# A change to a kernel

A Trainium2 kernel in raw Bass. Each change is traced through the code before it is run; then its result is given, and at the end why.

## The inputs

From the reference program:

~~~python
kernel_name = 'mk_hybrid_d1_jaxref_r8_379b2b'
~~~

The reference program's inputs, by name, type and shape:

~~~text
L0_attn_a_x: float32 [4, 512, 128]
L0_attn_a_Wq: float32 [128, 128]
L0_attn_a_Wk: float32 [128, 128]
L0_attn_a_Wv: float32 [128, 128]
L0_attn_a_Wo: float32 [128, 128]
L0_attn_a_bo: float32 [128]
L0_attn_b_A: float32 [256, 16]
L0_attn_b_Bm: float32 [256, 16]
L0_attn_b_Cm: float32 [16, 256]
L0_attn_b_Dv: float32 [256]
L0_attn_b_W_dt: float32 [256, 1]
L0_attn_b_conv_w: float32 [256, 1, 3]
L0_attn_b_W_in: float32 [512, 128]
L0_attn_b_W_out: float32 [128, 256]
L0_ffn_Wg: float32 [8, 128]
L0_ffn_bg: float32 [8]
L0_ffn_bias: float32 [8]
L0_ffn_W1: float32 [8, 512, 128]
L0_ffn_b1: float32 [8, 512]
L0_ffn_W2: float32 [8, 128, 512]
L0_ffn_b2: float32 [8, 128]
L0_ffn_Ws1: float32 [512, 128]
L0_ffn_bs1: float32 [512]
L0_ffn_Ws2: float32 [128, 512]
L0_ffn_bs2: float32 [128]
~~~

## The kernel

This version passes the check below. Parts that the changes do not touch are left out, as marked.

~~~python
from contextlib import ExitStack
import numpy as np
import concourse.bass as bass
from concourse import mybir
ALU = mybir.AluOpType
ACT = mybir.ActivationFunctionType
AX = mybir.AxisListType
F32 = mybir.dt.float32
F16 = mybir.dt.float16
I32 = mybir.dt.int32
BF16 = mybir.dt.bfloat16
P = 128
D = 128
B = 4
L = 512
TT = L // P
# ... lines 17 to 23 stand in the diff
C = F // P
N = 16
# ... lines 26 to 31 left out
HP = H // 2
PAIRS = B * HP
QUADS = PAIRS // 2
MAX_UNITS = ((0, 1), (2,), (3,))
# ... lines 36 to 43 stand in the diff
HALVES = ((0, 3), (1, 2))
Q = 4
PIECES = 8
PIECE = X * F // PIECES
PRODUCTS = [(0, 0), (1, 0), (0, 1)]
ORDER = [E] + list(range(E))
GATE_PAD = 16
# ... lines 51 to 63 stand in the diff
TOP = 2.0 ** 14
EXPONENT = 0x7F800000
TINY = 2.0 ** -60
RING = 3
# ... lines 68 to 100 left out
GROUPS = (0, 4, 13, 26, NT)
EXPERTS = (0, 13, 26, NT)
IN_RANGE = "a tile's expert is a count of at most E, its rows lie below E + 1 lists"
BIAS_ROWS = 3 * E * C
# ... lines 105 to 114 left out
NEAR = 2
# ... lines 116 to 125 left out
NORMS = 8
# ... lines 127 to 185 left out
def count_of(unit):
    return HOMES[unit][1]
# ... lines 188 to 194 stand in the diff
        def sem(name):
            return ctx.enter_context(nc.semaphore(name))
        ps = ctx.enter_context(nc.psum_tensor("ps", [P, 8, 512], F32))
# ... lines 198 to 213 left out
        neg_eye = sb("neg_eye", [P, 2, P], BF16)
        mask_qk = sb("mask_qk", [P, 2, P], BF16)
        mask_kq = sb("mask_kq", [P, 2, P], BF16)
        ones = sb("ones", [2, P])
        minus_half = sb("minus_half", [P, TT])
# ... lines 219 to 221 left out
        x_all = sb("x_all", [P, B, TT, D])
# ... lines 223 to 239 left out
        rope_c = sb("rope_c", [P, TT, 2 * D])
        rope_s = sb("rope_s", [P, TT, 2 * D])
        q_words = sb("q_words", [P, 4096])
        k_words = sb("k_words", [P, 2048])
        parts = q_words[:, 0:1536].bitcast(BF16).rearrange("p (n k l) -> p n k l", n=PARTS, k=2)
        qk_rows = q_words[:, 1536:3584].rearrange("p (k s l) -> p k s l", k=2, s=2)
        cos, sin = (k_words[:, L * i:L * (i + 1)] for i in range(2))
        max_words = sb("max_words", [P, 2, 2, TT])
        max_rows = sb("max_rows", [4 * TT, 2, P], BF16)
        v_flat = sb("v_tok", [P, 2 * TT * HP * VS + VW])
        v_tok = v_flat[:, 0:2 * TT * HP * VS].rearrange("p (a t g w) -> p a t g w", a=2, t=TT, g=HP)
        fold = sb("fold", [P, Q * VW])
        heads_arena = sb("heads_arena", [P, 8192])
        kT, q1T = (heads_arena[:, 4096 * i:4096 * (i + 1)].bitcast(BF16).rearrange("p (b a l) -> p b a l", b=2, a=HP)
                   for i in range(2))
        probs = sb("probs", [P, 2, 2, PROBS])
        weighed = sb("weighed", [P, L])
        rec = sb("rec", [P, TT, Q])
        att = sb("att", [P, TT, D])
        attT = sb("attT", [P, L])
# ... lines 260 to 281 left out
        tops = sb("tops", [P, 4])
        bounds = sb("bounds", [P, 4])
# ... lines 284 to 291 left out
        def part(t, at, shape, dt=F32):
# ... lines 293 to 298 left out
        which = part(weighed, 7 * NT, [NT, C], BF16)
# ... lines 300 to 329 left out
        decay, step = (q_words[0:N, 3072 + L * i:3072 + L * (i + 1)] for i in range(2))
# ... lines 331 to 348 left out
        slot_free = [sem(f"slot_free{s}") for s in range(RING)]
        x_loaded = [sem(f"x_loaded{b}") for b in range(B)]
        consts_in = sem("consts_in")
        ident_in = sem("ident_in")
        ffn_in = sem("ffn_in")
        scan_in = sem("scan_in")
        pads_set = sem("pads_set")
# ... lines 356 to 360 left out
        tops_found = sem("tops_found")
        bounds_ready = sem("bounds_ready")
# ... lines 363 to 365 left out
        var_ready = sem("var_ready")
        rstd_ready = sem("rstd_ready")
        xna_ready = sem("xna_ready")
        ident16_ready = sem("ident16_ready")
# ... lines 370 to 376 stand in the diff
        max_copied = sem("max_copied")
        max_placed = [sem(f"max_placed{i}") for i in range(2)]
# ... lines 379 to 387 left out
        zeroed = sem("zeroed")
# ... lines 389 to 423 left out
        far_combined = sem("far_combined")
        xnT_ready = sem("xnT_ready")
# ... lines 426 to 434 stand in the diff
        scan_loads = [(a_mat, a_in), (bm, bm_in), (cm, cm_in), (wdt, wdt_in), (conv, conv_in),
                      ]
        fills = []
        for r in range(FFNS):
            fills += [(r, i, i * B * L + j * FILL_ROWS * P, FILL_ROWS * P) for i in range(E) for j in range(B * L // (FILL_ROWS * P))]
            fills += [(r, i, E * B * L + (i - E) * P, P) for i in range(E, FILLS)]
# ... lines 441 to 463 left out
        def slot_of(unit):
            return TURN[unit] % RING
        def bank(unit, k=0):
            return 2 * slot_of(unit) + k
        def filled(unit):
            return TURN[unit] // RING + 1
        def half_bank(n):
            return ps[:, Q2_BANK, (n % 2) * (L // 2):(n % 2 + 1) * (L // 2)].bitcast(BF16)
        @block.sync
        def _(sp):
# ... lines 474 to 529 stand in the diff
            sp.dma_start(b1e, b1e_in).then_inc(late_in, 16)
            sp.dma_start(dv_rows, dv_in).then_inc(late_in, 16)
            def tiles(r):
# ... lines 533 to 536 left out
                def weights_from(s):
                    end = min([g for g in GROUPS if g > s])
                    weights_at.extend(numbers(weight_row[0:1, s:end], E * P))
                def rows_from(s):
                    end = min([g for g in GROUPS if g > s])
# ... lines 542 to 562 left out
                for b in range(B):
                    sp.wait_ge(scattered[b], 16 * 2 * TT * (r + 1))
# ... lines 565 to 575 left out
                for q in range(YT):
                    sp.wait_ge(y_stored[q], 16 * len(range(q, (r + 1) * NT, YT)))
                for m in range(NEAR * TT):
# ... lines 579 to 584 stand in the diff
                sp.dma_start(out_dram[m // TT][:, m % TT], x_all[:, m // TT, m % TT]).then_inc(out_stored, 16)
            sp.wait_ge(out_stored, 16 * B * TT)
        @block.gpsimd
        def _(pool):
            def inverse_root(n):
                pool.wait_ge(var_ready, n + 1)
# ... lines 591 to 597 stand in the diff
            nc.gpsimd.memset(ones[:], 1.0)
            nc.gpsimd.memset(route[:], 1.0)
            nc.gpsimd.memset(score[:], -1.0)
# ... lines 601 to 607 stand in the diff
                                        ALU.add).then_inc(bias_added, 1)
            steps = [0]
            def link(ins):
# ... lines 611 to 649 stand in the diff
                norms[0] += 1
            def root_and_shift(n):
                inverse_root(n)
# ... lines 653 to 657 left out
            def combine(b):
                for t in range(TT):
                    pool.wait_ge(gathered[b * TT + t], 16)
                at = 2 * (b - NEAR)
# ... lines 662 to 667 left out
            def bias_table():
                pool.wait_ge(scales_ready, 1)
                pool.wait_ge(late_in, 80)
                rows = slice(0, BIAS_ROWS)
                scaled, rest = (bias_tmp[rows, i * P:(i + 1) * P] for i in range(2))
                high, low = bias_parts[rows, 0, :], bias_parts[rows, 1, :]
# ... lines 674 to 683 left out
            def split_rows(r, b):
# ... lines 685 to 690 left out
                high, low = (xrow_of(r, b)[:, :, k * D:(k + 1) * D] for k in range(2))
                link(nc.gpsimd.tensor_copy(high, xf_of(r, b)))
                nc.gpsimd.tensor_tensor(low, xf_of(r, b), high, ALU.subtract).then_inc(rows_ready, 1)
            def scatter(r, b):
# ... lines 695 to 700 left out
                for t in range(TT):
                    for k in range(2):
# ... lines 703 to 705 left out
                        nc.gpsimd.indirect_dma_start(rows_dram[r].ap(), bass.IndirectOffsetOnAxis(ap=idx[:, r, b, t, k:k + 1], axis=0),
                                                     xrow_words_of(r, b)[:, t, :].bitcast(I32), None).then_inc(scattered[b], 16)
            def tiles(r):
                def store(s):
# ... lines 710 to 713 left out
                    nc.gpsimd.indirect_dma_start(y_dram.ap(), bass.IndirectOffsetOnAxis(ap=goes_to[:, n % AT_GO:n % AT_GO + 1], axis=0),
# ... lines 715 to 718 left out
                next_root()
# ... lines 720 to 726 stand in the diff
            for b in range(1, B):
# ... lines 728 to 738 left out
            root_and_shift(last_norm)
# ... lines 740 to 745 stand in the diff
            root_and_shift(last_norm + 2)
# ... lines 747 to 753 left out
        def _(act):
# ... lines 755 to 767 stand in the diff
                    act.wait_ge(pv_made, n - 1)
                size = sum(L - P * j for j in PROB_UNITS[u])
                nc.scalar.activation(probs[:, n % 2, :, PROB_AT[u]:PROB_AT[u] + size], ps[:, of:of + 2, 0:size],
                                     ACT.Exp).then_inc(slot_free[slot_of(("T", n, u))], 1)
            def take_weighed(g):
                act.wait_ge(pv_made, 2 * g + 2)
                nc.scalar.copy(weighed[:], ps[:, PV_BANK, :]).then_inc(weighed_ready, 1)
            def pre_tokens(a):
                of = take(("xn", a))
                nc.scalar.copy(xnT[:], ps[:, of, :]).then_inc(slot_free[slot_of(("xn", a))], 1)
# ... lines 778 to 790 stand in the diff
                of = take(("v", a))
                for q in range(2):
                    ins = nc.scalar.copy(v_tok[:, a % 2, :, :, 2 * VW * q:2 * VW * q + HD].rearrange("p t (g h) d -> p (t g) h d", h=2),
                                         ps[:, of, :].rearrange("p (g q h d) -> p q g h d", q=2, h=2, d=HD)[:, q])
                ins.then_inc(slot_free[slot_of(("v", a))], 1)
            def post_tokens(a):
                of = take(("at", a))
                nc.scalar.copy(attT[:], ps[:, of, :]).then_inc(slot_free[slot_of(("at", a))], 1)
            def take_high_weights(k, piece):
                raw, parts, scale = ((w1_raw, w1, up_scale), (w2_raw, w2, down_scale))[k]
                if k == 0 and piece == 0:
# ... lines 802 to 815 stand in the diff
                if n >= 2 and n % 2 == 0:
# ... lines 817 to 821 left out
                if n in XN_IN:
                    pre_tokens(XN_IN[n])
                if n in Q_IN:
                    pre_queries(Q_IN[n])
                if n in K_IN:
# ... lines 827 to 834 stand in the diff
            def scan_constants():
                of = take2(("wa",))
                nc.scalar.copy(wa[:], ps[0:N, of, 0:1]).then_inc(bank_free[of], 1)
                of = take2(("sw",))
                nc.scalar.copy(step_w[:], ps[:, of, 0:STEP_AT + N]).then_inc(bank_free[of], 1)
            def tokens_T(b):
# ... lines 841 to 843 left out
                nc.scalar.copy(xnT2[:, b % 2, :], ps[:, of, :]).then_inc(bank_free[of], 1)
            def tokens_T_high(b):
                of = take2(("gx", 1, b))
                act.wait_ge(x16_ready, B + b - 1)
                nc.scalar.copy(xnT2[:, b % 2, :], ps[:, of, :]).then_inc(xnT_ready, 1)
# ... lines 849 to 852 left out
            def apply(n, src, to, ready):
                act.wait_ge(shift_ready, n - 2 * B + 1)
                for t in range(TT):
                    nc.scalar.activation(to[:, t, :], src[:, t, :], ACT.Identity, bias=shift[:, n % NORMS, t:t + 1],
                                         scale=rstd[:, n % NORMS, t:t + 1]).then_inc(ready, 1)
# ... lines 858 to 1030 left out
        def _(pe):
# ... lines 1032 to 1037 left out
            def pre_tokens(a):
                to = give(("xn", a))
                for t in range(TT):
                    pe.wait_ge(xna_ready, a * TT + t + 1)
                    mm = pe.transpose(ps[:, to, t * P:(t + 1) * P], xn[:, t, :], ident[:])
                mm.then_inc(slot_full[slot_of(("xn", a))], 1)
            def pre_rows(a, name):
                to = give((name, a))
                read_by(("xn", a))
                at = 2 * D * ("q", "k").index(name)
                for i in range(2):
                    mm = pe.matmul(ps[:, to + i, :], wqkv[:, at + i * D:at + (i + 1) * D], xnT[:], start=True, stop=True)
                mm.then_inc(slot_full[slot_of((name, a))], 1)
            def pre_values(a):
# ... lines 1052 to 1055 left out
                mm.then_inc(slot_full[slot_of(("v", a))], 1)
            def scores(n, u):
# ... lines 1058 to 1064 stand in the diff
                    for h in range(2):
                        rows = slice(W2 * h, W2 * h + MAX_AT)
                        pe.matmul(ps[:, to + h, o:o + keys], q1T[rows, a % 2, p, t * P:(t + 1) * P],
                                  kT[rows, a % 2, p, 0:keys], start=True, stop=False)
                    for r in range(2):
                        for h in range(2):
                            rows = slice(W2 * h, W2 * h + W2)
# ... lines 1072 to 1074 left out
                mm.then_inc(slot_full[slot_of(("S", n, u))], 1)
# ... lines 1076 to 1080 left out
                             ident16[:]).then_inc(max_turned, 1)
            def scores_T(n, u):
# ... lines 1083 to 1089 stand in the diff
                    for h in range(2):
                        rows = slice(W2 * h, W2 * h + MAX_AT + 2)
                        pe.matmul(ps[:, to + h, o:o + size], kT[rows, a % 2, p, j * P:(j + 1) * P],
                                  q1T[rows, a % 2, p, j * P:L], start=True, stop=False)
                    for r in range(2):
                        for h in range(2):
                            rows = slice(W2 * h, W2 * h + W2)
# ... lines 1097 to 1099 left out
                mm.then_inc(slot_full[slot_of(("T", n, u))], 1)
            def weigh_values(n):
# ... lines 1102 to 1109 left out
                at = {j: PROB_AT[u] + sum(L - P * i for i in PROB_UNITS[u] if i < j) for u in range(3) for j in PROB_UNITS[u]}
# ... lines 1111 to 1132 left out
            def project(a):
# ... lines 1134 to 1137 left out
                mm.then_inc(slot_full[slot_of(("wo", a))], 1)
            def warm_up(products):
                zeros = weighed[:].bitcast(BF16)
                for _ in range(products):
                    pe.matmul(ps[:, Q2_BANK, :], zeros[:, 0:P], zeros[:, 0:L], start=True, stop=True, skip_group_check=True)
            pe.wait_ge(warm_ready, 1)
            warm_up(4)
            pe.wait_ge(x_loaded[0], 16)
            warm_up(3)
            pe.wait_ge(ident_in, 16)
# ... lines 1148 to 1165 stand in the diff
                for u in range(3):
                    scores(n, u)
            turn_max(0)
            for n in range(PAIRS):
                a, p = divmod(n, HP)
                ahead = n + 2 < PAIRS
# ... lines 1172 to 1210 left out
            def full(unit, mm):
                mm.then_inc(bank_full[bank_of(unit)], 1)
# ... lines 1213 to 1507 left out
        def _(dve):
# ... lines 1509 to 1515 left out
            pre_link = Links(pre_step)
            core_link = Links(core_step)
            post_link = Links(post_step)
            def take(unit):
                dve.wait_ge(slot_full[slot_of(unit)], filled(unit))
                return bank(unit)
            measured = [0]
            def norm_stats(src, link, scale=1.0, of_tiles=False, minus=False):
                at = measured[0] % NORMS
                measured[0] += 1
                if not of_tiles:
                    for t in range(TT):
                        ins = nc.vector.bn_stats(stats[:, t, :], src[:, t, :])
                    link(ins)
                mean_e, sq_e, mean_o, sq_o = (stats[:, :, i] for i in (1, 2, 4, 5))
                nc.vector.tensor_tensor(mean_sum[:], mean_e, mean_o, ALU.add)
                nc.vector.tensor_tensor(mean_dif[:], mean_e, mean_o, ALU.subtract)
                link(nc.vector.scalar_tensor_tensor(sq_sum[:], sq_e, D * EPS, sq_o, ALU.add, ALU.add))
                nc.vector.tensor_scalar(mean[:, at], mean_sum[:], -0.5 if minus else 0.5, None, ALU.mult)
                link(nc.vector.scalar_tensor_tensor(mean_dif[:], mean_dif[:], 0.25 / scale ** 2, mean_dif[:], ALU.mult, ALU.mult))
                nc.vector.scalar_tensor_tensor(var_eps[:, at], sq_sum[:], 1.0 / (D * scale ** 2), mean_dif[:], ALU.mult,
                                               ALU.add).then_inc(var_ready, 1)
            def norm_apply(n, src, to, ready):
                dve.wait_ge(rstd_ready, n + 1)
# ... lines 1540 to 1560 stand in the diff
                for t in MAX_UNITS[u]:
                    keys = P * (t + 1)
# ... lines 1563 to 1565 left out
                ins.then_inc(slot_free[slot_of(("S", n, u))], 1)
            def split_max(n):
                for u in range(3):
                    dve.wait_ge(slot_free[slot_of(("S", n, u))], filled(("S", n, u)))
                halves = max_words[:, n % 2].bitcast(BF16).rearrange("p h (t w) -> p h t w", w=2)
                nc.vector.tensor_tensor(halves[:, :, :, 0], max_words[:, n % 2], halves[:, :, :, 1], ALU.subtract).then_inc(split_done, 1)
# ... lines 1572 to 1578 stand in the diff
                of = take(("w", g))
                if q == 0 and a >= 1:
                    dve.wait_ge(slot_full[slot_of(("at", a - 1))], filled(("at", a - 1)))
                sums = ps[:, of, 0:TT * Q * VW].rearrange("p (t h w) -> p t h w", t=TT, h=Q)
                core_link(nc.vector.reciprocal(rec[:], sums[:, :, :, HD]))
                nc.vector.tensor_tensor(att[:, :, Q * q * HD:Q * (q + 1) * HD].rearrange("p t (h d) -> p t h d", h=Q),
                                        sums[:, :, :, 0:HD], rec[:].unsqueeze(3).broadcast_to([P, TT, Q, HD]),
                                        ALU.mult).then_inc(slot_free[slot_of(("w", g))], 1)
            def attention_post(a):
                of = take(("wo", a))
                dve.wait_ge(bias_added, a + 1)
                nc.vector.tensor_tensor(x_all[:, a].rearrange("p t d -> p (t d)"), ps[:, of, :],
                                        x_all[:, a].rearrange("p t d -> p (t d)"),
                                        ALU.add).then_inc(slot_free[slot_of(("wo", a))], 1)
# ... lines 1593 to 1608 left out
            def take_low_weights(k, piece):
                raw, parts, scale = ((w1_raw, w1, up_scale), (w2_raw, w2, down_scale))[k]
                raw, high, low = (piece_of(t, piece) for t in (raw, parts[:, 0], parts[:, 1]))
                dve.wait_ge(high_ready, k * PIECES + piece + 1)
                nc.vector.scalar_tensor_tensor(low, raw, scale[:], high, ALU.mult,
                                               ALU.subtract).then_inc(low_ready, 1)
# ... lines 1615 to 1639 left out
            def next_apply(src, to, ready):
                norm_apply(norms[0], src, to, ready)
                norms[0] += 1
            def tokens(b):
# ... lines 1644 to 1657 stand in the diff
                row_max(0, u)
            split_max(0)
# ... lines 1660 to 1664 left out
            for n in range(PAIRS):
# ... lines 1666 to 1677 left out
                if n in XN_IN:
# ... lines 1679 to 1698 stand in the diff
            for b in range(B - 1):
                tokens(b)
            def tokens_split(b):
                dve.wait_ge(bank_free[bank_of(("gx", 0, b))], count_of(("gx", 0, b)))
                high, low = (x16T4[:, b, v, :] for v in range(2))
                post_link(nc.vector.tensor_copy(high, xnT2[:, b % 2, :]))
                nc.vector.tensor_tensor(low, xnT2[:, b % 2, :], high, ALU.subtract).then_inc(x16_ready, 1)
            def tokens_low(b):
                dve.wait_ge(bank_free[bank_of(("gx", 1, b))], count_of(("gx", 1, b)))
                nc.vector.tensor_tensor(x16T[:, b % 2, 1, :], xnT2[:, b % 2, :], x16T[:, b % 2, 0, :], ALU.subtract).then_inc(x16_ready, 1)
# ... lines 1709 to 1728 left out
            def last_rows_low():
                dve.wait_ge(last_high_ready, 1)
                high, low = (xrow_of(1, B - 1)[:, :, v * D:(v + 1) * D] for v in range(2))
                nc.vector.tensor_tensor(low, xf_of(1, B - 1), high, ALU.subtract).then_inc(last_rows_ready, 1)
            def place(r, b):
                g = r * B + b
                if b == 0:
                    post_link(nc.vector.tensor_copy(filled_rows[:], grids[:, BASE_AT:BASE_AT + E]))
                of = take2(("gr", r, b))
                earlier = ps[:, of, 0:(TT + 1) * E].rearrange("p (t e) -> p t e", e=E)
                post_link(nc.vector.tensor_tensor(rows_of[:], earlier[:, 0:TT], filled_rows[:].unsqueeze(1).broadcast_to([P, TT, E]),
                                                  ALU.add))
                nc.vector.tensor_tensor(filled_rows[:], earlier[:, TT], filled_rows[:], ALU.add).then_inc(bank_free[of], 1)
                post_link(nc.vector.tensor_tensor(rows_of[:], rows_of[:], sel[:], ALU.mult))
                nc.vector.tensor_reduce(two_rows[:, :, 1], rows_of[:], AX.X, ALU.max)
                post_link(nc.vector.tensor_reduce(row_sum[:], rows_of[:], AX.X, ALU.add))
                post_link(nc.vector.tensor_tensor(two_rows[:, :, 0], row_sum[:], two_rows[:, :, 1], ALU.subtract))
                if r == 1 and b >= 2:
                    dve.wait_ge(scattered[b - 2], 16 * 2 * TT * 2)
                nc.vector.tensor_copy(xrow_words_of(r, b)[:, :, D], two_rows[:, :, 1])
                nc.vector.tensor_copy(xrow_words_of(r, b)[:, :, D + 1], grids[:, TOK_AT + b * TT:TOK_AT + (b + 1) * TT])
                nc.vector.tensor_copy(idx[:, r, b], two_rows[:]).then_inc(idx_ready, 1)
                post_link(nc.vector.tensor_tensor(of_row[:], rows_of[:].unsqueeze(2).broadcast_to([P, TT, 2, E]),
                                                  two_rows[:].unsqueeze(3).broadcast_to([P, TT, 2, E]), ALU.is_equal))
                post_link(nc.vector.tensor_tensor(of_row[:], of_row[:], route[:, :, 0:E].unsqueeze(2).broadcast_to([P, TT, 2, E]),
                                                  ALU.mult))
                post_link(nc.vector.tensor_reduce(wts_raw[:], of_row[:], AX.X, ALU.add))
                post_link(nc.vector.tensor_scalar(wts[:, r, b], wts_raw[:], down_back[:], None, ALU.mult))
# ... lines 1757 to 1856 left out
            def scan_conv(b):
                for c in range(2):
                    dve.wait_ge(centre_ready, b * 2 + c + 1)
                    ins = nc.vector.scalar_tensor_tensor(xcv[:, b % 2, c, 1:L], ps[:, bank_of(("xc", b, c)), 0:L - 1], conv[:, c, 0:1],
                                                         xcv[:, b % 2, c, 1:L], ALU.mult, ALU.add)
                post_link(ins)
                for c in range(2):
                    of = bank_of(("xc", b, c))
                    ins = nc.vector.scalar_tensor_tensor(xcv[:, b % 2, c, 0:L - 1], ps[:, of, 1:L], conv[:, c, 2:3],
# ... lines 1866 to 1968 left out
def shape_constants():
    inv_freq = (1.0 / np.float32(10000.0) ** (np.arange(0, HD, 2, dtype=np.float32) / np.float32(HD))).astype(np.float32)
    ang = np.arange(L, dtype=np.float32)[:, None] * inv_freq[None, :]
    cos = np.repeat(np.cos(ang), 2, axis=-1)
    sin = np.repeat(np.sin(ang), 2, axis=-1) * np.where(np.arange(HD) % 2 == 0, -1.0, 1.0)
    def table(a):
        return np.tile(np.repeat(a.T, HP, 0), (2, 1)).astype(np.float32)
    def halves(a):
        return np.tile(a.reshape(2, W2, P).transpose(1, 0, 2), (2, 1, 1)).astype(mybir.dt.np(BF16))
    later = np.arange(P)[None, :] > np.arange(P)[:, None]
    rows = np.arange(P)
# ... lines 1980 to 1989 left out
    for i in range(FILLS):
        grids[:, FILL_AT + D + 2 * i] = ROWS
        grids[:, FILL_AT + D + 2 * i + 1] = 2 + P * i + rows
    return {
        "grids": grids, "counts": np.stack([later, np.ones((P, P))], 1).astype(mybir.dt.np(BF16)),
        "cos": table(cos), "sin": table(sin),
        "fold": np.tile(np.eye(Q * VW, dtype=np.float32).reshape(2, 2, VW, Q * VW).transpose(1, 0, 2, 3).reshape(Q * VW, Q * VW), (2, 1)),
# ... lines 1997 to 2003 stand in the diff
    swapped = rows[:, np.arange(HD) ^ 1]
    return rows.ravel(), swapped.ravel()
def kernel(**inputs):
# ... lines 2007 to 2013 left out
    arrays = {
# ... lines 2015 to 2034 left out
        "b1e": np.tile(a["L0_ffn_b1"].reshape(E * C, P), (3, 1)),
# ... lines 2036 to 2047 left out
~~~

## The check

Each version is built for the chip and then run in the instruction-level simulator with its race detector on. The run must end, and the outputs must be finite and agree with the reference within bounds. A version can fail by a data race, a semaphore race, a deadlock, NaN or inf, wrong values, a read of memory that it has not written, or a refusal by the build. The simulator fills memory that was never written with NaN and refuses most reads of bytes that still belong to an earlier tile.

## Change 1, to the kernel above

~~~diff
--- before.py
+++ after.py
@@ -17,7 +17,7 @@
 H = 16
 HD = D // H
 W2 = 64
-MAX_AT = 6 * HD
+MAX_AT = W2 - 2
 E = 8
 X = E + 1
 F = 512
@@ -36,8 +36,8 @@
 PROB_UNITS = ((0,), (1,), (2, 3))
 PROB_AT = (0, L, 2 * L - P)
 PROBS = sum(L - P * j for j in range(TT))
-STATS_IN = {0: 3, 1: 11}
-TOPS_TO = [0, 2, 5, 8, 11, 14, 15] + [16] * (PAIRS - 6)
+STATS_IN = {0: 2, 7: 3}
+TOPS_TO = [0, 0, 0, 2, 5, 8, 11, 14, 15] + [16] * (PAIRS - 8)
 OW = 32
 VW = 16
 VS = 2 * VW + HD + 1
@@ -51,13 +51,14 @@
 Q_SLOTS = ((0, 2, 4), (1, 3), (5,))
 K_SLOTS = ((0, 3, 5), (1, 2), (4,))
 PARTS = len(Q_SLOTS)
-PLACINGS = 4 * 6
-XN_IN = {0: 1, 6: 2, 14: 3}
-Q_IN = {1: 1, 7: 2, 15: 3}
-K_IN = {1: 1, 8: 2, 16: 3}
-V_IN = {2: 1, 9: 2, 17: 3}
-SLOTS_IN = {4: (1, 0), 5: (1, 1), 6: (1, 2), 12: (2, 0), 13: (2, 1), 14: (2, 2), 20: (3, 0), 21: (3, 1), 22: (3, 2)}
+PLACINGS = [(part, k, slot) for part in range(PARTS) for k in range(2) for slot in (Q_SLOTS, K_SLOTS)[k][part]]
+XN_IN = {0: 1, 2: 2, 10: 3}
+Q_IN = {0: 1, 3: 2, 11: 3}
+K_IN = {1: 1, 4: 2, 12: 3}
+V_IN = {1: 1, 9: 2, 17: 3}
+SLOTS_IN = {4: (1, 0, 6), 5: (1, 6, 12), **{8 * b - 6 + i: (b, 3 * i, 3 * i + 3) for b in (2, 3) for i in range(4)}}
 FILL_ROWS = 4
+EARLY_FILLS = 2 * PAIRS - len(SLOTS_IN)
 FFN_LINKS = 7
 SCAN_LINKS = 9
 X_SCALE = 2.0 ** 12
@@ -188,7 +189,7 @@
 def hybrid_block_kernel(nc, x_in, wqkv_in, wo_in, bo_in, w1_in, b1_in, w2_in, b2_in, wg_in, gate_rows_in,
                         a_in, bm_in, cm_in, dv_in, wdt_in, conv_in, win_in, win_rows_in, wout_in, b1e_in, grids_in,
                         counts_in,
-                        cos_in, sin_in, fold_in, ident_dram, neg_eye_in, mask_qk_in, mask_kq_in, minus_in, out):
+                        cos_in, sin_in, fold_in, ident_dram, neg_eye_in, mask_qk_in, mask_kq_in, out):
     with ExitStack() as ctx:
         def sb(name, shape, dt=F32):
             return ctx.enter_context(nc.sbuf_tensor(name, shape, dt))
@@ -370,7 +371,11 @@
         warm_ready = sem("warm_ready")
         wqkv_in_place = sem("wqkv_in_place")
         q_parts = sem("q_parts")
-        k_parts = sem("k_parts")
+        first_k_parts = sem("first_k_parts")
+        first_step = sem("first_step")
+        parts_ready = sem("parts_ready")
+        heads_set = sem("heads_set")
+        tables_in = sem("tables_in")
         placed = sem("placed")
         split_done = sem("split_done")
         max_turned = sem("max_turned")
@@ -426,9 +431,7 @@
         out_stored = sem("out_stored")
         x_dram = x_in.rearrange("b (t p) d -> b p t d", p=P)
         out_dram = out.rearrange("b (t p) d -> b p t d", p=P)
-        minus_rows = minus_in.unsqueeze(1).broadcast_to([2, 2 * HP, L])
-        attn_loads = [(cos, cos_in), (sin, sin_in), (kT[MAX_AT:MAX_AT + 2].rearrange("p b a l -> p (b a) l"), minus_rows),
-                      (kT[W2 + MAX_AT:W2 + MAX_AT + 2].rearrange("p b a l -> p (b a) l"), minus_rows), (fold, fold_in), (neg_eye, neg_eye_in), (mask_qk, mask_qk_in),
+        attn_loads = [(fold, fold_in), (neg_eye, neg_eye_in), (mask_qk, mask_qk_in),
                       (mask_kq, mask_kq_in), (wo, wo_in), (bo, bo_in)]
         ffn_loads = [(wg, wg_in), (gate_rows, gate_rows_in), (w1_raw, w1_in),
                      (b1, b1_in), (w2_raw, w2_in), (b2, b2_in), (grids, grids_in), (counts, counts_in)]
@@ -474,56 +477,56 @@
             sp.dma_start(x_all[:, 0], x_dram[0]).then_inc(x_loaded[0], 16)
             sp.dma_start(ident[:], ident_dram).then_inc(ident_in, 16)
             sp.dma_start(wqkv[:], wqkv_in).then_inc(wqkv_in_place, 16)
+            sp.dma_start(cos, cos_in).then_inc(tables_in, 16)
+            sp.dma_start(sin, sin_in).then_inc(tables_in, 16)
+            sp.dma_start(x_all[:, 1], x_dram[1]).then_inc(x_loaded[1], 16)
             for dst, src in attn_loads:
                 sp.dma_start(whole(dst), src).then_inc(consts_in, 16)
-            sp.dma_start(x_all[:, 1], x_dram[1]).then_inc(x_loaded[1], 16)
-            def place(b, k, part, slot):
-                to = (q1T, kT)[k]
-                for h in range(2):
-                    at = W2 * h + HD * slot
-                    sp.dma_start(to[at:at + HD, b % 2], parts[W2 * h:W2 * h + W2, part, k, :]).then_inc(placed, 16)
-            for part in range(PARTS):
+            def place(b, part, k, slot):
+                sp.dma_start((q1T, kT)[k][slot::HD, b % 2], parts[:, part, k, :]).then_inc(placed, 16)
+            sp.wait_ge(heads_set, 2)
+            for k in range(2):
+                sp.wait_ge((q_parts, first_k_parts)[k], 1)
+                for slot in (Q_SLOTS, K_SLOTS)[k][0]:
+                    place(0, 0, k, slot)
+            for part in range(1, PARTS):
                 sp.wait_ge(q_parts, part + 1)
                 for slot in Q_SLOTS[part]:
-                    place(0, 0, part, slot)
+                    place(0, part, 0, slot)
             for b in (2, 3):
                 sp.dma_start(x_all[:, b], x_dram[b]).then_inc(x_loaded[b], 16)
             for dst, src in scan_loads:
                 sp.dma_start(whole(dst), src).then_inc(scan_in, 16)
-            sp.wait_ge(ffn_in, 16 * len(ffn_loads))
             def place_max(n):
                 a, p = divmod(n, HP)
                 sp.wait_ge(max_copied, n + 1)
-                for h in range(2):
-                    for w in range(2):
-                        at, of = W2 * h + MAX_AT + w, 2 * TT * h + w
-                        sp.dma_start(q1T[at:at + 1, a % 2, p, :].rearrange("w (t k) -> w t k", t=TT),
-                                     max_rows[of:of + 2 * TT - 1:2, n % 2, :].unsqueeze(1)).then_inc(max_placed[n % 2], 16)
+                for w in range(2):
+                    sp.dma_start(q1T[MAX_AT + w::W2, a % 2, p, :].rearrange("h (t k) -> h t k", t=TT),
+                                 max_rows[w::2, n % 2, :]).then_inc(max_placed[n % 2], 16)
             def fill(r, i, start, rows):
                 of = grids[:, FILL_AT + 2 * i:FILL_AT + 2 * i + ROW // 2].bitcast(I32)
                 sp.dma_start(rows_dram[r].ap()[start:start + rows, :].rearrange("(n p) d -> p n d", p=P),
                              of.unsqueeze(1).broadcast_to([P, rows // P, ROW // 2])).then_inc(zeroed, 16)
-            def place_third(b, third):
-                placings = [(part, k, slot) for part in range(PARTS) for k in range(2) for slot in (Q_SLOTS, K_SLOTS)[k][part]]
-                for part, k, slot in placings[4 * third:4 * third + 4]:
-                    sp.wait_ge(k_parts, PARTS * b + part + 1)
-                    place(b, k, part, slot)
+            def place_some(b, start, end):
+                sp.wait_ge(heads_set, 4)
+                for part, k, slot in PLACINGS[start:end]:
+                    sp.wait_ge(parts_ready, PARTS * (b - 1) + part + 1)
+                    place(b, part, k, slot)
             of_parts = weights_dram.ap().rearrange("(x p) (w f) -> p w x f", p=P, w=2)
+            sp.wait_ge(ffn_in, 16 * len(ffn_loads))
             filled_to = 0
             for n in range(PAIRS):
                 place_max(n)
                 if n in SLOTS_IN:
-                    place_third(*SLOTS_IN[n])
-                elif n >= 1:
-                    for r, i, start, rows in fills[filled_to:filled_to + FILL_ROWS]:
-                        fill(r, i, start, rows)
-                    filled_to += FILL_ROWS
-            for r, i, start, rows in fills[filled_to:]:
-                fill(r, i, start, rows)
+                    place_some(*SLOTS_IN[n])
+                for r, i, start, rows in fills[filled_to:filled_to + (1 if n in SLOTS_IN else 2)]:
+                    fill(r, i, start, rows)
+                filled_to += 1 if n in SLOTS_IN else 2
+            assert filled_to == EARLY_FILLS
             sp.wait_ge(low_ready, PIECES)
             for w in range(2):
                 sp.dma_start(of_parts[:, w], w1[:, w]).then_inc(weights_stored, 16)
-            sp.wait_ge(k_parts, PARTS * B)
+            sp.wait_ge(parts_ready, PARTS * (B - 1))
             sp.dma_start(win, win_in).then_inc(late_in, 16)
             sp.dma_start(win_rows, win_rows_in).then_inc(late_in, 16)
             sp.dma_start(wout, wout_in).then_inc(late_in, 16)
@@ -579,6 +582,8 @@
                     sp.dma_start(yg[:, m // TT, m % TT], y_dram.ap()[SPARE + 2 * P * m:SPARE + 2 * P * (m + 1), :].rearrange("(p k) d -> p k d", k=2)
                                  ).then_inc(gathered[m], 16)
             tiles(0)
+            for r, i, start, rows in fills[EARLY_FILLS:]:
+                fill(r, i, start, rows)
             tiles(1)
             for m in range(1, B * TT, 2):
                 sp.wait_ge(combined, NEAR * TT + m + 1)
@@ -591,7 +596,10 @@
                 nc.gpsimd.tensor_tensor(rstd[:, n % NORMS], var_eps[:, n % NORMS], minus_half[:], ALU.pow).then_inc(rstd_ready, 1)
             nc.gpsimd.memset(minus_half[:], -0.5).then_inc(pads_set, 1)
             nc.gpsimd.memset(v_flat[:], 0.0).then_inc(pads_set, 1)
+            nc.gpsimd.memset(kT[:, 0].rearrange("p a l -> p (a l)"), -1.0).then_inc(heads_set, 1)
             pool.wait_ge(pads_set, 2)
+            inverse_root(0)
+            pool.wait_ge(xna_ready, TT)
             nc.gpsimd.memset(v_tok[:, :, :, :, HD:HD + 1], 1.0)
             nc.gpsimd.memset(v_tok[:, :, :, :, 2 * VW + HD:2 * VW + HD + 1], 1.0).then_inc(pads_set, 1)
             nc.gpsimd.memset(bias_rows[:].bitcast(I32), 0)
@@ -601,7 +609,6 @@
             nc.gpsimd.memset(taken[:], -1.0)
             nc.gpsimd.memset(step_inner[:, :, 0:STEP_AT], 0.0)
             nc.gpsimd.memset(step_inner[:, :, STEP_AT:], 1.0 / ED).then_inc(pads_set, 1)
-            inverse_root(0)
             def add_bias(a):
                 pool.wait_ge(xna_ready, (a + 1) * TT)
                 nc.gpsimd.tensor_tensor(x_all[:, a], x_all[:, a], bo[:].unsqueeze(1).broadcast_to([P, TT, D]),
@@ -611,39 +618,41 @@
                 steps[0] += 1
                 ins.then_inc(pool_step, 1)
                 pool.wait_ge(pool_step, steps[0])
-            def rope(a, of):
-                pool.wait_ge(slot_free[slot_of(("k", a))], filled(("k", a)))
-                many = of.stop - of.start
-                plain, swapped = (qk_rows[:, of, i, :] for i in range(2))
-                x, rest = (t.rearrange("p t d -> p (t d)").rearrange("p (k l) -> p k l", k=2)[:, of] for t in (rope_c[:], rope_s[:]))
-                high, middle, low = (parts[:, i, of, :] for i in range(PARTS))
-                if a >= 1:
-                    pool.wait_ge(slot_free[slot_of(("q", a))], filled(("q", a)))
-                nc.gpsimd.tensor_tensor(x, plain, cos.unsqueeze(1).broadcast_to([P, many, L]), ALU.mult)
-                link(nc.gpsimd.tensor_tensor(rest, swapped, sin.unsqueeze(1).broadcast_to([P, many, L]), ALU.mult))
+            def rope(a):
+                for name in ("q", "k"):
+                    pool.wait_ge(slot_free[slot_of((name, a))], filled((name, a)))
+                plain, swapped = (qk_rows[:, :, i, :] for i in range(2))
+                x, rest = (t.rearrange("p t d -> p (t d)").rearrange("p (k l) -> p k l", k=2) for t in (rope_c[:], rope_s[:]))
+                high, middle, low = (parts[:, i] for i in range(PARTS))
+                done = PARTS * (a - 1)
+                nc.gpsimd.tensor_tensor(x, plain, cos.unsqueeze(1).broadcast_to([P, 2, L]), ALU.mult)
+                link(nc.gpsimd.tensor_tensor(rest, swapped, sin.unsqueeze(1).broadcast_to([P, 2, L]), ALU.mult))
                 link(nc.gpsimd.tensor_tensor(x, x, rest, ALU.add))
-                if a >= 1:
-                    pool.wait_ge(placed, 16 * PLACINGS * a)
-                nc.gpsimd.tensor_copy(high, x).then_inc(k_parts, 1)
-                pool.wait_ge(k_parts, PARTS * a + 1)
+                pool.wait_ge(placed, 16 * len(PLACINGS) * a)
+                nc.gpsimd.tensor_copy(high, x).then_inc(parts_ready, 1)
+                pool.wait_ge(parts_ready, done + 1)
                 link(nc.gpsimd.tensor_tensor(rest, x, high, ALU.subtract))
-                nc.gpsimd.tensor_copy(middle, rest).then_inc(k_parts, 1)
-                pool.wait_ge(k_parts, PARTS * a + 2)
-                nc.gpsimd.tensor_tensor(low, rest, middle, ALU.subtract).then_inc(k_parts, 1)
-                pool.wait_ge(k_parts, PARTS * a + 3)
+                nc.gpsimd.tensor_copy(middle, rest).then_inc(parts_ready, 1)
+                pool.wait_ge(parts_ready, done + 2)
+                nc.gpsimd.tensor_tensor(low, rest, middle, ALU.subtract).then_inc(parts_ready, 1)
+                pool.wait_ge(parts_ready, done + 3)
+            pool.wait_ge(q_parts, PARTS)
+            pool.wait_ge(first_k_parts, PARTS)
+            inverse_root(1)
+            nc.gpsimd.memset(kT[:, 1].rearrange("p a l -> p (a l)"), -1.0).then_inc(heads_set, 1)
+            nc.gpsimd.memset(q1T[:, 1].rearrange("p a l -> p (a l)").bitcast(I32), 0).then_inc(heads_set, 1)
             pool.wait_ge(consts_in, 16 * len(attn_loads))
-            rope(0, slice(1, 2))
             add_bias(0)
-            inverse_root(1)
-            for a in range(1, B):
-                add_bias(a)
-                rope(a, slice(0, 2))
-                if a + 1 < B:
-                    inverse_root(a + 1)
-                if a == 1:
-                    pool.wait_ge(tops_found, 1)
-                    nc.gpsimd.partition_all_reduce(bounds[:, 0:3], tops[:, 0:3], P,
-                                                   bass.bass_isa.ReduceOp.max).then_inc(bounds_ready, 1)
+            inverse_root(2)
+            add_bias(1)
+            rope(1)
+            add_bias(2)
+            rope(2)
+            inverse_root(3)
+            pool.wait_ge(tops_found, 1)
+            nc.gpsimd.partition_all_reduce(bounds[:, 0:3], tops[:, 0:3], P, bass.bass_isa.ReduceOp.max).then_inc(bounds_ready, 1)
+            add_bias(3)
+            rope(3)
             norms = [B]
             def next_root():
                 inverse_root(norms[0])
@@ -720,7 +729,7 @@
             for b in range(B - 1):
                 split_rows(0, b)
             bias_table()
-            pool.wait_ge(zeroed, 16 * len(fills))
+            pool.wait_ge(zeroed, 16 * EARLY_FILLS)
             next_root()
             scatter(0, 0)
             split_rows(0, 3)
@@ -740,6 +749,7 @@
             split_rows(1, 0)
             residual(2)
             root_and_shift(last_norm + 1)
+            pool.wait_ge(zeroed, 16 * len(fills))
             scatter(1, 0)
             split_rows(1, 1)
             residual(3)
@@ -755,13 +765,19 @@
             def take(unit):
                 act.wait_ge(slot_full[slot_of(unit)], filled(unit))
                 return bank(unit)
-            def place_first_keys():
-                for part in range(PARTS):
-                    act.wait_ge(k_parts, part + 1)
+            def cast(of, part):
+                nc.scalar.copy(parts[:, part, of, :], (rope_c, rope_s)[part][:].rearrange("p t d -> p (t d)")[:, of * L:(of + 1) * L]
+                               ).then_inc((q_parts, first_k_parts)[of], 1)
+            def first_parts():
+                for part in range(2):
+                    for of in range(2):
+                        act.wait_ge(first_step, 2 * part + of + 1)
+                        cast(of, part)
+                act.wait_ge(heads_set, 2)
+                for part in range(1, PARTS):
+                    act.wait_ge(first_k_parts, part + 1)
                     for slot in K_SLOTS[part]:
-                        for h in range(2):
-                            at = W2 * h + HD * slot
-                            nc.scalar.dma_start(kT[at:at + HD, 0], parts[W2 * h:W2 * h + W2, part, 1, :]).then_inc(placed, 16)
+                        nc.scalar.dma_start(kT[slot::HD, 0], parts[:, part, 1, :]).then_inc(placed, 16)
             def exps(n, u):
                 of = take(("T", n, u))
                 if u == 0 and n >= 2:
@@ -778,13 +794,13 @@
             def pre_queries(a):
                 of = take(("q", a))
                 if a >= 2:
-                    act.wait_ge(k_parts, PARTS * a)
+                    act.wait_ge(parts_ready, PARTS * (a - 1))
                 nc.scalar.activation(qk_rows[:, 0].rearrange("p s l -> p (s l)"), ps[:, of:of + 2, :].rearrange("p a l -> p (a l)"),
                                      ACT.Identity, scale=1.0 / HD).then_inc(slot_free[slot_of(("q", a))], 1)
             def pre_keys(a):
                 of = take(("k", a))
-                if a >= 1:
-                    act.wait_ge(k_parts, PARTS * a)
+                if a >= 2:
+                    act.wait_ge(parts_ready, PARTS * (a - 1))
                 nc.scalar.copy(qk_rows[:, 1].rearrange("p s l -> p (s l)"),
                                ps[:, of:of + 2, :].rearrange("p a l -> p (a l)")).then_inc(slot_free[slot_of(("k", a))], 1)
             def pre_values(a):
@@ -802,14 +818,14 @@
                     act.wait_ge(scales_ready, 1)
                 raw, high = piece_of(raw, piece), piece_of(parts[:, 0], piece)
                 nc.scalar.activation(high, raw, ACT.Identity, scale=scale[:]).then_inc(high_ready, 1)
-            act.wait_ge(x_loaded[0], 16)
+            act.wait_ge(warm_ready, 1)
+            nc.scalar.activation(attT[:, 0:1], weighed[:, 0:1], ACT.Exp)
+            pre_tokens(0)
+            first_parts()
             for dst, src in ffn_loads:
                 nc.scalar.dma_start(whole(dst), src).then_inc(ffn_in, 16)
-            pre_tokens(0)
-            pre_keys(0)
             act.wait_ge(pads_set, 3)
             pre_values(0)
-            place_first_keys()
             for n in range(PAIRS):
                 a, p = divmod(n, HP)
                 exps(n, 0)
@@ -827,8 +843,8 @@
                     pre_keys(K_IN[n])
                 if n in V_IN:
                     pre_values(V_IN[n])
-                if 11 <= n < 27:
-                    take_high_weights((n - 11) // PIECES, (n - 11) % PIECES)
+                if 13 <= n < 29:
+                    take_high_weights((n - 13) // PIECES, (n - 13) % PIECES)
             def take2(unit):
                 act.wait_ge(bank_full[bank_of(unit)], count_of(unit))
                 return bank_of(unit)
@@ -1058,7 +1074,7 @@
                 a, p = divmod(n, HP)
                 to = give(("S", n, u))
                 if u == 0 and p == 0:
-                    pe.wait_ge(placed, 16 * PLACINGS * (a + 1))
+                    pe.wait_ge(placed, 16 * len(PLACINGS) * (a + 1))
                 o = 0
                 for t in MAX_UNITS[u]:
                     keys = P * (t + 1)
@@ -1083,7 +1099,7 @@
                 a, p = divmod(n, HP)
                 to = give(("T", n, u))
                 if u == 0:
-                    pe.wait_ge(max_placed[n % 2], 64 * (n // 2 + 1))
+                    pe.wait_ge(max_placed[n % 2], 32 * (n // 2 + 1))
                 o = 0
                 for j in PROB_UNITS[u]:
                     size = L - P * j
@@ -1148,18 +1164,18 @@
             pe.wait_ge(var_ready, 1)
             warm_up(3)
             pre_tokens(0)
+            warm_up(5)
             pe.wait_ge(wqkv_in_place, 16)
             pre_rows(0, "q")
             pre_rows(0, "k")
             pre_values(0)
             pe.wait_ge(consts_in, 16 * len(attn_loads))
-            warm_up(3)
-            for part in range(PARTS):
-                pe.wait_ge(q_parts, part + 1)
+            for step in range(4):
+                pe.wait_ge(first_step, step + 1)
                 warm_up(4)
-            for part in range(PARTS):
-                pe.wait_ge(k_parts, part + 1)
-                warm_up(4)
+            for of in (q_parts, first_k_parts):
+                pe.wait_ge(of, PARTS)
+                warm_up(6)
             pe.wait_ge(ident16_ready, 1)
             pe.wait_ge(pads_set, 4)
             for n in range(2):
@@ -1540,21 +1556,23 @@
                 for t in range(TT):
                     nc.vector.tensor_scalar(to[:, t, :], src[:, t, :], mean[:, n % NORMS, t:t + 1], rstd[:, n % NORMS, t:t + 1],
                                             ALU.subtract, ALU.mult).then_inc(ready, 1)
-            def rope_queries():
-                of = take(("q", 0))
-                x, rest = (t.rearrange("p t d -> p (t d)")[:, 0:L] for t in (rope_c[:], rope_s[:]))
-                high, middle, low = (parts[:, i, 0, :] for i in range(PARTS))
-                nc.vector.scalar_tensor_tensor(x, ps[:, of, :], 1.0 / HD, cos, ALU.mult, ALU.mult)
-                nc.vector.scalar_tensor_tensor(rest, ps[:, of + 1, :], 1.0 / HD, sin, ALU.mult, ALU.mult
-                                               ).then_inc(slot_free[slot_of(("q", 0))], 1)
-                dve.wait_ge(slot_free[slot_of(("q", 0))], filled(("q", 0)))
-                pre_link(nc.vector.tensor_tensor(x, x, rest, ALU.add))
-                nc.vector.tensor_copy(high, x).then_inc(q_parts, 1)
-                dve.wait_ge(q_parts, 1)
-                pre_link(nc.vector.tensor_tensor(rest, x, high, ALU.subtract))
-                nc.vector.tensor_copy(middle, rest).then_inc(q_parts, 1)
-                dve.wait_ge(q_parts, 2)
-                nc.vector.tensor_tensor(low, rest, middle, ALU.subtract).then_inc(q_parts, 1)
+            def rope_first():
+                x, rest = (t.rearrange("p t d -> p (t d)").rearrange("p (k l) -> p k l", k=2) for t in (rope_c[:], rope_s[:]))
+                ready = (q_parts, first_k_parts)
+                for k, name in enumerate(("q", "k")):
+                    of = take((name, 0))
+                    scale = (1.0 / HD, 1.0)[k]
+                    nc.vector.scalar_tensor_tensor(x[:, k], ps[:, of, :], scale, cos, ALU.mult, ALU.mult)
+                    nc.vector.scalar_tensor_tensor(rest[:, k], ps[:, of + 1, :], scale, sin, ALU.mult, ALU.mult
+                                                   ).then_inc(slot_free[slot_of((name, 0))], 1)
+                    dve.wait_ge(slot_free[slot_of((name, 0))], filled((name, 0)))
+                    nc.vector.tensor_tensor(x[:, k], x[:, k], rest[:, k], ALU.add).then_inc(first_step, 1)
+                for k in range(2):
+                    dve.wait_ge(ready[k], 1)
+                    nc.vector.tensor_tensor(rest[:, k], x[:, k], parts[:, 0, k, :], ALU.subtract).then_inc(first_step, 1)
+                for k in range(2):
+                    dve.wait_ge(ready[k], 2)
+                    nc.vector.tensor_tensor(parts[:, 2, k, :], rest[:, k], parts[:, 1, k, :], ALU.subtract).then_inc(ready[k], 1)
             def row_max(n, u):
                 a, p = divmod(n, HP)
                 of, o = take(("S", n, u)), 0
@@ -1572,7 +1590,7 @@
             def copy_max(n):
                 dve.wait_ge(max_turned, n + 1)
                 if n >= 2:
-                    dve.wait_ge(max_placed[n % 2], 64 * (n // 2))
+                    dve.wait_ge(max_placed[n % 2], 32 * (n // 2))
                 nc.vector.tensor_copy(max_rows[:, n % 2, :], half_bank(n)[0:4 * TT, 0:P]).then_inc(max_copied, 1)
             def divide(g):
                 a, q = divmod(g, 4)
@@ -1644,14 +1662,15 @@
                 next_apply(x_all[:, b], xf4[:, b], xf_ready)
             nc.vector.memset(weighed[:], 0.0).then_inc(warm_ready, 1)
             nc.vector.memset(ps[:, PV_BANK, :], 0.0).then_inc(pv_cleared, 1)
+            nc.vector.memset(q1T[:, 0].rearrange("p a l -> p (a l)").bitcast(I32), 0).then_inc(heads_set, 1)
             dve.wait_ge(x_loaded[0], 16)
             norm_stats(x_all[:, 0], pre_link)
             dve.wait_ge(ident_in, 16)
             nc.vector.tensor_copy(ident_f16[:], ident[:])
             nc.vector.tensor_copy(ident16[:], ident[:]).then_inc(ident16_ready, 1)
             norm_apply(0, x_all[:, 0], xn, xna_ready)
-            dve.wait_ge(consts_in, 16 * len(attn_loads))
-            rope_queries()
+            dve.wait_ge(tables_in, 32)
+            rope_first()
             dve.wait_ge(x_loaded[1], 16)
             norm_stats(x_all[:, 1], pre_link)
             for u in range(3):
@@ -1679,20 +1698,20 @@
                     norm_apply(XN_IN[n], x_all[:, XN_IN[n]], xn, xna_ready)
                 if a >= 1 and p == 2:
                     attention_post(a - 1)
-                if n == STATS_IN.get(a):
-                    dve.wait_ge(x_loaded[a + 2], 16)
-                    norm_stats(x_all[:, a + 2], pre_link)
+                if n in STATS_IN:
+                    dve.wait_ge(x_loaded[STATS_IN[n]], 16)
+                    norm_stats(x_all[:, STATS_IN[n]], pre_link)
                 for piece in range(TOPS_TO[n], TOPS_TO[n + 1]):
                     find_tops(piece // PIECES, piece % PIECES)
-                if n == 6:
+                if n == 8:
                     join_tops()
-                if n == 9:
+                if n == 11:
                     set_bounds()
-                if n == 10:
+                if n == 12:
                     set_scales()
-                if 12 <= n < 28:
-                    take_low_weights((n - 12) // PIECES, (n - 12) % PIECES)
-                if n == 28:
+                if 14 <= n < 30:
+                    take_low_weights((n - 14) // PIECES, (n - 14) % PIECES)
+                if n == 30:
                     scan_weights()
             for b in range(B - 1):
                 norm_stats(x_all[:, b], core_link, X_SCALE)
@@ -1997,7 +2016,6 @@
         "ident": np.eye(P, dtype=np.float32),
         "neg_eye": halves(NEG_ROOT * np.eye(P)),
         "mask_qk": halves(-NEG_ROOT * later), "mask_kq": halves(-NEG_ROOT * later.T),
-        "minus": np.full((2, L), -1, mybir.dt.np(BF16)),
     }
 def row_orders():
     rows = np.arange(D).reshape(HP, 2, HD).transpose(1, 2, 0)
~~~

### Trace

1. Hunks, in order.
- Constants: `MAX_AT` 48 to 62; `STATS_IN`, `TOPS_TO`; `PLACINGS` becomes a list of 12; new `XN_IN`, `Q_IN`, `K_IN`, `V_IN`, `SLOTS_IN`, `EARLY_FILLS`.
- Signature and arrays: `minus` removed.
- Semaphores: `k_parts` replaced by `first_k_parts`, `first_step`, `parts_ready`, `heads_set`, `tables_in`.
- SP: cos/sin on `tables_in`; strided placing into `q1T`/`kT`; two max DMAs per pair; fills split in two.
- Pool: memsets of `kT` and `q1T`; `rope` only for batches 1 to 3; `zeroed` waited twice.
- ACT: `cast`, `first_parts`, early Exp, later `ffn_loads`, weights at n=13.
- PE: warm-ups, `placed` and `max_placed` counts.
- DVE: memset of `q1T[:, 0]`, `rope_first`, moved statistics, tops and weights.

2. Layout. `table` repeats each frequency row HP=8 times and tiles twice, so parts row is 64h+8d+p. The destination `[slot::HD, b % 2]` has 16 partitions, row 8(8h+d)+slot, with p and L inside. Flat order maps 64h+8d+p to row 64h+8d+slot, pair p. Both sides hold 65,536 elements. The old form paired [8,8,512] with [64,512] in the same flat order. The leading destination dim steps partitions, so the later dims stay in the row.

3. Are unplaced rows harmless? Slots run 0 to 5, so rows with residue 6 or 7 below row 62 of each half are only memset: q to 0, k to -1. The products are 0. `scores` reads rows 0:62 of each half, including d=7 slots at 56 to 61. `scores_T` adds rows 62, 63 (residues 6, 7), where k is -1 and q is the max. Stale maxima of batch 0 in buffer 0 lie in rows 62, 63, which `scores` does not read. The removed `minus` rows are replaced by the memset.

4. Max placing. `q1T[MAX_AT + w::W2]` gives rows 62+w and 126+w, [2,4,128]; `max_rows[w::2]` gives 8 rows in order h, t. That is 1024 elements each. Two DMAs per pair give 32 per use, matching `32 * (n // 2 + 1)` on PE and `32 * (n // 2)` in `copy_max`.

5. Are memsets ordered before the placings? `heads_set` gets one from Pool (kT 0) and one from DVE (q1T 0); SP and ACT wait for 2. Could Pool's later two increments stand in for DVE's? They come after `q_parts` 3, whose third increment is DVE's, issued after its own q1T memset on a FIFO engine. So 2 cannot be met without both. `place_some` waits 4, all increments. PE's wait for all of `placed` carries this order to its reads.

6. `rope_first`. `first_step` goes 1 (q add), 2 (k add), 3 (q rest), 4 (k rest); ACT waits `2 * part + of + 1` = 1, 2, 3, 4. DVE waits `ready[k]` 1 before subtracting and 2 before low; ACT increments 1 and 2, DVE increments 3. Each increment depends on the previous one. DVE's same-engine read of x and rest needs a semaphore, as the Trainium skill's VectorE page warns: the add follows the `slot_free` wait on the later of the two products; the subtract follows ACT's cast, which waited on the add; the low part follows ACT's cast of rest. `cos` and `sin` are covered by `tables_in` 32, the total of the two DMAs. The in-place rest write follows its reader through the same chain.

7. Placings count. Batch 0: SP 3+3+2+1 = 9, ACT 2+1 = 3, total 12, so `placed` is 192. PE waits 192(a+1). `rope(1)` waits 192 before overwriting parts, `rope(2)` 384, `rope(3)` 576. `parts_ready` after rope(a) is 3a; `place_some(1)` waits 1..3, batch 2 waits 4..6, batch 3 waits 7..9. A later batch cannot fill an earlier count because its parts follow that wait. `SLOTS_IN`: n=4 gives [0:6], n=5 gives [6:12], n=10..13 and 18..21 give threes.

8. Is kT buffer 0 overwritten too early at n=10? SP first waits `max_copied` 11, which follows `max_turned` 11 and therefore `scores(10)` on PE. Scores run two pairs ahead (`ahead = n + 2 < PAIRS`), which puts pair 7's `scores_T` earlier; the exact loop lines are left out. At n=18 buffer 1 behaves the same. The other direction: batch 2 is complete at SP n=13, before PE's scores(16), which belong to iteration 14. No cycle appears.

9. Pool against DVE and ACT. Pool inverse_root(0) needs `var_ready` 1 and precedes the wait for `xna_ready` 4. `pads_set` reaches 4 before Pool waits on `q_parts`. inverse_root(1) uses batch 1 statistics, taken before the pair loop; inverse_root(2) needs DVE n=0 statistics, after norm_apply(1). rope(1) needs ACT n=0 and n=1. ACT n=3 waits `parts_ready` 3, supplied by rope(1). add_bias(2) needs DVE n=2. rope(2) needs ACT n=3, 4 and SP n=5. inverse_root(3) needs DVE n=7 and serves XN at n=10. Tops end at n=8; bounds are wanted at n=11. rope(3) needs ACT n=12. Every edge points backwards.

10. Is scratch reused safely? `qk_rows` is not used by batch 0 now, so batch 1 needs no wait; batches 2 and 3 wait for 3 and 6. rope(1) writes rope_c and rope_s after both parts semaphores reach 3. `xnT`: V(1) is taken at ACT n=1 before XN(2) at n=2; V(2) at 9 before XN(3) at 10. `v_tok` buffer 0 at n=9 follows `pv_made` 8.

11. `xn` at DVE n=2 overwrites what PE transposed for batch 1. `norm_apply` has only the `rstd_ready` wait, so the guard is DVE's prior wait on scores. PE's pre_tokens(1) position and DVE's loop start are left out. Likewise XN and Q of batch 1 now share n=0; ACT takes xn before q, and `pre_rows` has `read_by(("xn", a))`. Whether PE and the turn list keep that order is not printed.

12. Fills. `SLOTS_IN` has 10 entries, EARLY_FILLS = 54; the loop issues 10 + 22·2 = 54, so the assert holds. Later fills follow SP's `tiles(0)`, which waits on `scattered`, after Pool's 864 wait; they cannot fill it. r=0 has 32 + FILLS-8 fills; FILLS is not printed, and r=0 is covered if FILLS is at most 30. The old loop's capacity, 22·4 = 88, does not bound it. Pool waits for all before scatter(1, 0), after batch work of r=0; no printed line makes tiles(0) wait on that. The grids token columns are still used by `place(1, b)`; whether the fill columns survive is not printed.

13. Weights. `TOPS_TO` has 9+24 = 33 entries; piece 15 falls at n=8, before `join_tops`. Scales at n=12, ACT high at 13..28, DVE low at 14..29, counts k·8+piece+1. `scan_weights` moves to n=30, its first consumers in PE being after the loop.

14. Small items. The Exp reads `weighed` after `warm_ready` and writes attT, rewritten later by the same engine. The q1T memset through I32 covers 2048 words of zero, the kT memset 4096 bf16. PE operand rows start at 0 or 64 with 62 or 64 rows. The first `ffn_loads` wait depends only on `first_parts`, and SP's wait for `ffn_in` comes after its own placings, so no cycle.

15. Weighing. No printed line fails. The riskiest new access is the strided placing over memset rows, closed by `sp.wait_ge(heads_set, 2)` and `sp.wait_ge(heads_set, 4)`. Remaining risk sits in the left-out PE loop, the turn list and FILLS; a fault there would most likely be a race on `xn` or a deadlock. The forecast is a pass.

Verdict before the run: it passes the check (chance of passing: 77 in 100).

### Result

The version passed the check. It also gave the right result on a Trainium2 chip.

## Why change 1 passed

A near version failed with a data race:

~~~text
RaceCondition: Single-core race (core 0)
READ(minus_half) without proper synchronization with prior op WRITE(minus_half) which is Pool instruction #5, but this READ is only synchronized with Pool instructions through #4.
Prior Instruction I-1732 :  PL Memset out=[dt.float32@minus_half_set:[[4, 128], [1, 4]]] mode=Const constant=3204448256  update:S[pads_set]++1
Current Instruction I-1736 :  PL TensorTensor wait:S[var_ready]>=1 out=[dt.float32@rstd_set:[[32, 128], [1, 4]]] in=[dt.float32@var_eps_set:[[32, 128], [1, 4]], dt.float32@minus_half_set:[[4, 128], [1, 4]]] op=AluOpType.pow  update:S[rstd_ready]++1
~~~

From that version to this one:

~~~diff
--- before.py
+++ after.py
@@ -598,6 +598,6 @@
             nc.gpsimd.memset(v_flat[:], 0.0).then_inc(pads_set, 1)
             nc.gpsimd.memset(kT[:, 0].rearrange("p a l -> p (a l)"), -1.0).then_inc(heads_set, 1)
+            pool.wait_ge(pads_set, 2)
             inverse_root(0)
-            pool.wait_ge(pads_set, 2)
             pool.wait_ge(xna_ready, TT)
             nc.gpsimd.memset(v_tok[:, :, :, :, HD:HD + 1], 1.0)
~~~

The easiest place to break was the early `inverse_root(0)`. It moved from behind the Pool memsets to near the top, so that DVE's `norm_apply(0, ...)` gets `rstd_ready` sooner. It must precede `pool.wait_ge(xna_ready, TT)`, because `xna_ready` depends on that root.

Its `pow` reads `minus_half`, which Pool's first printed memset writes with `.then_inc(pads_set, 1)`. The new version puts `pool.wait_ge(pads_set, 2)` before the root. Four `pads_set` increments are printed, all on Pool. Numbers three and four come after this wait, so 2 means that the `minus_half` and `v_flat` memsets are both complete.

The near version had the root before that wait. The message names the pair: memset I-1732 (Pool instruction #5) and TensorTensor I-1736, whose only wait is `var_ready` >= 1. `var_ready` comes from DVE and orders nothing after the memset; Pool was synchronized only through #4. The kernel before the change had the same wait ahead of its later root.

The deciding rule is the message's: program order on Pool does not order this read. The Trainium skill's GPSIMD page says consecutive Pool instructions are no barrier between cores and names reads of another core's partitions as the hazard. Both operands here cover 128 partitions from the same start, so that page does not predict stale data for this pair. The near version on a chip: not run.

The trace in hindsight. The forecast was right. Steps 5, 6, 7 and 9 carried it: memsets before placings, the `first_step` chain, 12 placings giving 192, and an acyclic Pool order. Step 9 noted that the root "precedes the wait for `xna_ready` 4" but never asked what orders its read of `minus_half`, so the near version's fault went untested.

Recounting gives 12 placings, 10 `SLOTS_IN` entries, 54 early fills, 864 and 33 `TOPS_TO` entries.

Steps 8, 11 and 12 rested on left-out lines: the PE pair loop, the guard on `xn`, and FILLS with the fill columns. The pass settles that the simulator met no race or deadlock there on this run; the chip run shows only a right result.

To carry over. When a Pool instruction is moved up past a wait, list each operand it reads, including constants set by an earlier Pool memset, and check that a wait from which that memset's completion follows, or an explicit drain, still comes first; a wait on another engine's semaphore does not cover it where that increment does not itself follow the memset, as with `var_ready` here.
